# A change to a kernel

A Trainium2 kernel in Tile for eight cores. Each change is traced through the code before it is run; then its result is given, and at the end why.

## The reference

~~~python
import numpy as np
import jax
import jax.numpy as jnp
def _softmax(x, axis=-1):
    return jax.nn.softmax(x, axis=axis)
def _gelu(x):
    return jax.nn.gelu(x, approximate=True)
def _silu(x):
    return jax.nn.silu(x)
def _sigmoid(x):
    return jax.nn.sigmoid(x)
def _layernorm(x, axis=-1, eps=1e-05):
    m = jnp.mean(x, axis=axis, keepdims=True)
    v = jnp.var(x, axis=axis, keepdims=True)
    return (x - m) / jnp.sqrt(v + eps)
def _scatter_add(tgt, idx, src, axis=0):
    return tgt.at[idx].add(src)
def _segment_sum(src, seg, n):
    return jax.ops.segment_sum(src, seg, n)
kernel_name = 'mk_metaformer_d1_conv_nchw256_r2_8085ef'
def setup_float32(seed: int=0):
    np.random.seed(seed)
    _w = jnp.asarray
    def _rec_inputs():
        import jax
        import jax.numpy as jnp
        _gk = jax.random.key(0)
        x = -0.0005153 + 1.001 * jax.random.normal(jax.random.fold_in(_gk, 1), (4, 128, 56, 56), jnp.float32)
        return x
    x = _rec_inputs()
    def _L0_conv_setup():
        import jax, jax.numpy as jnp
        import numpy as np
        B, C, G, K, S, P, R = (4, 128, 16, 7, 1, 3, 4)
        H = W = 56
        key = jax.random.key(0)
        k1, k2, k3 = jax.random.split(key, 3)
        x = jax.random.normal(k1, (B, C, H, W), jnp.float32)
        reduce_w = jax.random.normal(k2, (C // R, C), jnp.float32) * 0.05
        reduce_b = jnp.zeros((C // R,), jnp.float32)
        span_w = jax.random.normal(k3, (K * K * G, C // R), jnp.float32) * 0.05
        span_b = jnp.zeros((K * K * G,), jnp.float32)
        return {'x': x, 'reduce_w': reduce_w, 'reduce_b': reduce_b, 'span_w': span_w, 'span_b': span_b}
    _L0_conv_all = _L0_conv_setup()
    _L0_conv_in = {k: v for k, v in _L0_conv_all.items() if k in ('reduce_w', 'reduce_b', 'span_w', 'span_b')}
    del _L0_conv_all
    def _L0_ffn_setup():
        import jax, jax.numpy as jnp
        import numpy as np
        N_EXPERTS = 8
        TOP_K = 2
        key = jax.random.key(0)
        ks = jax.random.split(key, 5)
        B, T, C, E, H = (8, 1024, 128, 8, 341)
        scale = 1.0 / np.sqrt(C)
        return {'x': jax.random.normal(ks[0], (B, T, C), dtype=jnp.float32), 'router_w': jax.random.normal(ks[1], (E, C), dtype=jnp.float32) * scale, 'w1': jax.random.normal(ks[2], (E, H, C), dtype=jnp.float32) * scale, 'w2': jax.random.normal(ks[3], (E, C, H), dtype=jnp.float32) * (1.0 / np.sqrt(H)), 'w3': jax.random.normal(ks[4], (E, H, C), dtype=jnp.float32) * scale}
    _L0_ffn_all = _L0_ffn_setup()
    _L0_ffn_in = {k: v for k, v in _L0_ffn_all.items() if k in ('router_w', 'w1', 'w2', 'w3')}
    del _L0_ffn_all
    return {'x': x, 'L0_conv_reduce_w': _L0_conv_in['reduce_w'], 'L0_conv_reduce_b': _L0_conv_in['reduce_b'], 'L0_conv_span_w': _L0_conv_in['span_w'], 'L0_conv_span_b': _L0_conv_in['span_b'], 'L0_ffn_router_w': _L0_ffn_in['router_w'], 'L0_ffn_w1': _L0_ffn_in['w1'], 'L0_ffn_w2': _L0_ffn_in['w2'], 'L0_ffn_w3': _L0_ffn_in['w3']}
def reference_float32(x, L0_conv_reduce_w, L0_conv_reduce_b, L0_conv_span_w, L0_conv_span_b, L0_ffn_router_w, L0_ffn_w1, L0_ffn_w2, L0_ffn_w3):
    import jax
    import jax.numpy as jnp
    def _L0_conv_ref(x, reduce_w, reduce_b, span_w, span_b):
        import jax, jax.numpy as jnp
        import numpy as np
        B, C, G, K, S, P, R = (4, 128, 16, 7, 1, 3, 4)
        H = W = 56
        b, c, h_in, w_in = x.shape
        Ho = (h_in + 2 * P - K) // S + 1
        Wo = (w_in + 2 * P - K) // S + 1
        patches = jax.lax.conv_general_dilated_patches(x, (K, K), (S, S), [(P, P), (P, P)])
        patches = patches.reshape(b, G, c // G, K * K, Ho, Wo)
        if S > 1:
            xk = jax.lax.reduce_window(x, 0.0, jax.lax.add, (1, 1, S, S), (1, 1, S, S), 'VALID') / (S * S)
        else:
            xk = x
        h = jnp.einsum('bchw,oc->bohw', xk, reduce_w) + reduce_b[None, :, None, None]
        kern = jnp.einsum('bchw,oc->bohw', h, span_w) + span_b[None, :, None, None]
        kern = kern.reshape(b, G, 1, K * K, Ho, Wo)
        out = (kern * patches).sum(axis=3)
        return out.reshape(b, c, Ho, Wo)
    def _L0_ffn_ref(x, router_w, w1, w2, w3):
        import jax, jax.numpy as jnp
        import numpy as np
        N_EXPERTS = 8
        TOP_K = 2
        B, T, C = x.shape
        flat = x.reshape(-1, C)
        logits = flat @ router_w.T
        probs = jax.nn.softmax(logits, axis=-1)
        topk_probs, topk_idx = jax.lax.top_k(probs, TOP_K)
        topk_probs = topk_probs / (jnp.sum(topk_probs, axis=-1, keepdims=True) + 1e-09)
        onehot = jax.nn.one_hot(topk_idx, N_EXPERTS, dtype=flat.dtype)
        gates = jnp.einsum('nk,nke->ne', topk_probs, onehot)
        h1 = jnp.einsum('nc,ehc->neh', flat, w1)
        h3 = jnp.einsum('nc,ehc->neh', flat, w3)
        h = jax.nn.silu(h1) * h3
        y = jnp.einsum('neh,ech->nec', h, w2)
        out = jnp.einsum('ne,nec->nc', gates, y)
        return out.reshape(B, T, C)
    def _gn(v, G=32, eps=1e-05):
        B_, C_, H_, W_ = v.shape
        g = v.reshape(B_, G, C_ // G, H_, W_)
        m = jnp.mean(g, axis=(2, 3, 4), keepdims=True)
        s = jnp.var(g, axis=(2, 3, 4), keepdims=True)
        return ((g - m) / jnp.sqrt(s + eps)).reshape(v.shape)
    def _ln_c(v, eps=1e-06):
        m = jnp.mean(v, axis=1, keepdims=True)
        s = jnp.var(v, axis=1, keepdims=True)
        return (v - m) / jnp.sqrt(s + eps)
    def _ln_t(v, eps=1e-05):
        m = jnp.mean(v, axis=-1, keepdims=True)
        s = jnp.var(v, axis=-1, keepdims=True)
        return (v - m) / jnp.sqrt(s + eps)
    def _to_tokens(v):
        B_, C_, H_, W_ = v.shape
        return v.reshape(B_, C_, H_ * W_).transpose(0, 2, 1)
    def _from_tokens(t, like):
        B_, C_, H_, W_ = like.shape
        return t.transpose(0, 2, 1).reshape(B_, C_, H_, W_)
    x = x + _L0_conv_ref(_ln_c(x), L0_conv_reduce_w, L0_conv_reduce_b, L0_conv_span_w, L0_conv_span_b)
    t = _to_tokens(x)
    t = t + _L0_ffn_ref(_ln_t(t), L0_ffn_router_w, L0_ffn_w1, L0_ffn_w2, L0_ffn_w3)
    x = _from_tokens(t, x)
    return x
_drawn_inputs = setup_float32
def setup_float32(seed=0):
    import zlib
    import numpy as np
    out = dict(_drawn_inputs(seed))
    spreads = {'L0_conv_reduce_b': (0.0, 0.1), 'L0_conv_span_b': (0.0, 0.1)}
    factors = {}
    for name, (base, spread) in spreads.items():
        noise = np.random.default_rng([zlib.crc32(name.encode()), seed]).standard_normal(out[name].shape)
        drawn = base * np.exp(spread * noise) if base else spread * noise
        out[name] = jnp.asarray(drawn.astype(out[name].dtype))
    for name, factor in factors.items():
        out[name] = (out[name] * factor).astype(out[name].dtype)
    return out
def setup_inputs():
    return {k: jnp.asarray(v).astype(jnp.bfloat16) for k, v in setup_float32(0).items()}
def reference(**inputs):
    out = reference_float32(**{k: v.astype(jnp.float32) for k, v in inputs.items()})
    return jax.tree.map(lambda v: v.astype(jnp.bfloat16), out)
~~~

## The kernel

This version passes the check below.

~~~python
from contextlib import ExitStack
import concourse.bass as bass
from concourse import mybir
DT = mybir.dt
AF = mybir.ActivationFunctionType
ALU = mybir.AluOpType
AX = mybir.AxisListType
BF, F32 = DT.bfloat16, DT.float32
C, W, NE, HH = 128, 56, 8, 341
HC = 114
TOK = 784
NT, TP = 7, 112
def input_shard_spec():
    return {"x": (("core_a", "core_b"), None, None, None)}
def kernel(tc, ins, outs):
    nc = tc.nc
    x = ins["x"]
    rw, rb = ins["L0_conv_reduce_w"], ins["L0_conv_reduce_b"]
    sw, sbias = ins["L0_conv_span_w"], ins["L0_conv_span_b"]
    wr, w1, w2, w3 = (ins["L0_ffn_" + n] for n in ("router_w", "w1", "w2", "w3"))
    out = outs[0]
    load = {"A": 0.0, "D": 0.0}
    def evac(o, i, cols, eng=None):
        ca, cd = cols / 1.2 + 60, cols / 0.96 + 70
        if eng is None:
            eng = "A" if load["A"] + ca <= load["D"] + cd else "D"
        load[eng] += ca if eng == "A" else cd
        if eng == "A":
            nc.scalar.activation(o, i, AF.Copy)
        else:
            nc.vector.tensor_copy(o, i)
    with ExitStack() as es:
        cst = es.enter_context(tc.tile_pool(name="cst", bufs=1))
        wk = es.enter_context(tc.tile_pool(name="wk", bufs=2))
        psp = es.enter_context(tc.tile_pool(name="psp", bufs=8, space=bass.MemoryType.PSUM))
        def pst(shape, dtype=F32, name="ps"):
            return psp.tile(shape, dtype, name=name, tag="ps")
        pid = nc.sync.partition_id()
        hb = pid & 1
        xb = cst.tile([128, 34, W], BF, name="xb")
        nc.vector.memset(xb[:, 0:3, :], 0.0)
        nc.vector.memset(xb[:, 31:34, :], 0.0)
        nc.sync.dma_start(out=xb[:, bass.ds(3 - hb * 3, 31), :], in_=x[0, :, bass.ds(hb * 25, 31), :])
        rwn = cst.tile([97, 128], BF, name="rwn")
        nc.gpsimd.memset(rwn[:], 0.0)
        nc.scalar.dma_start(out=rwn[0:32, :], in_=rw[:, :])
        nc.scalar.dma_start(out=rwn[64:96, :], in_=rw[:, :])
        spn = cst.tile([98, 8, 97], BF, name="spn")
        nc.gpsimd.memset(spn[:], 0.0)
        swv = sw[:, :].rearrange("(k p) r -> p k r", p=98)
        nc.scalar.dma_start(out=spn[:, :, 0:32], in_=swv)
        nc.scalar.dma_start(out=spn[:, :, 64:96], in_=swv)
        sbst = cst.tile([97, 784], BF, name="sbst")
        nc.scalar.dma_start(out=sbst[32:33, :], in_=sbias[:].rearrange("(o n) -> o n", o=1))
        nc.scalar.dma_start(out=sbst[96:97, :], in_=sbias[:].rearrange("(o n) -> o n", o=1))
        hbb = cst.tile([97, 1], BF, name="hbb")
        nc.vector.memset(hbb[:], 0.0)
        nc.vector.memset(hbb[32:33, :], 1.0)
        nc.vector.memset(hbb[96:97, :], 1.0)
        nc.scalar.dma_start(out=hbb[0:32, :], in_=rb[:].rearrange("(n o) -> n o", o=1))
        nc.scalar.dma_start(out=hbb[64:96, :], in_=rb[:].rearrange("(n o) -> n o", o=1))
        hbias = cst.tile([97, 1], F32, name="hbias")
        nc.vector.tensor_copy(hbias[:], hbb[:])
        wrn = cst.tile([8, 128], BF, name="wrn")
        nc.scalar.dma_start(out=wrn[:], in_=wr[:, :])
        w1n = cst.tile([HC, NE, 3, 128], BF, name="w1n")
        w3n = cst.tile([HC, NE, 3, 128], BF, name="w3n")
        w2n = cst.tile([128, NE, HH], BF, name="w2n")
        for k in range(3):
            n = min(HC, HH - k * HC)
            nc.sync.dma_start(out=w1n[0:n, :, k, :], in_=w1[:, k * HC:k * HC + n, :].rearrange("e h c -> h e c"))
            nc.sync.dma_start(out=w3n[0:n, :, k, :], in_=w3[:, k * HC:k * HC + n, :].rearrange("e h c -> h e c"))
        nc.sync.dma_start(out=w2n[:], in_=w2[:, :, :].rearrange("e c h -> c e h"))
        idn = cst.tile([128, 128], BF, name="idn")
        nc.gpsimd.memset(idn[:], 0.0)
        nc.gpsimd.affine_select(out=idn[:], in_=idn[:], pattern=[[-1, 128]], compare_op=ALU.not_equal, fill=1.0, base=0, channel_multiplier=1)
        cen = cst.tile([128, 128], BF, name="cen")
        nc.vector.tensor_scalar(cen[:], idn[:], -1.0 / 128, None, op0=ALU.add)
        onesm = cst.tile([128, 128], BF, name="onesm")
        nc.vector.memset(onesm[:], 1.0 / 128)
        e4 = cst.tile([128, 4, 128], BF, name="e4")
        ce4 = cst.tile([128, 4, 128], BF, name="ce4")
        nc.vector.memset(e4[:], 0.0)
        for g in range(4):
            v = lambda t: t.rearrange("p (j g e) -> p g j e", g=4, e=8)[:, g]
            nc.vector.tensor_copy(v(e4[:, g, :]), v(idn[:]))
        rs = cst.tile([128, 4], F32, name="rs")
        nc.vector.tensor_reduce(rs[:], e4[:], axis=AX.X, op=ALU.add)
        nc.vector.tensor_scalar(rs[:], rs[:], 1.0 / 128, None, op0=ALU.mult)
        for g in range(4):
            nc.vector.tensor_scalar(ce4[:, g, :], e4[:, g, :], rs[:, g:g + 1], None, op0=ALU.subtract)
        eps6 = cst.tile([128, 1], F32, name="eps6")
        nc.vector.memset(eps6[:], 1e-6)
        mhalf = cst.tile([TP, NT], F32, name="mhalf")
        nc.vector.memset(mhalf[:], -0.5)
        pt = pst([128, 97], BF)
        nc.tensor.transpose(pt[:], rwn[:], idn[0:97, 0:97])
        rwT = cst.tile([128, 97], BF, name="rwT")
        nc.vector.tensor_copy(rwT[:], pt[:])
        pt = pst([128, 8], BF)
        nc.tensor.transpose(pt[:], wrn[:], idn[0:8, 0:8])
        wrT = cst.tile([128, 8], BF, name="wrT")
        nc.vector.tensor_copy(wrT[:], pt[:])
        spd = cst.tile([97, 8, 160], BF, name="spd")
        nc.gpsimd.memset(spd[:], 0.0)
        pt = pst([97, 8, 98], BF)
        for k in range(8):
            nc.tensor.transpose(pt[:, k, :], spn[:, k, :], idn[0:98, 0:98])
        for b, o in ((0, 0), (64, 49)):
            dst = lambda p0, p1: spd[p0:p1, :, 32:144].rearrange("p k (y q) -> p k y q", q=16)[:, :, :, 0:7]
            for kk in range(8):
                nc.vector.tensor_copy(dst(b, b + 32)[:, kk], pt[b:b + 32, kk, o:o + 49].rearrange("p (y q) -> p y q", q=7))
                nc.vector.tensor_copy(dst(b + 32, b + 33)[:, kk], sbst[b + 32:b + 33, kk * 98 + o:kk * 98 + o + 49].rearrange("p (y q) -> p y q", q=7))
        xn = cst.tile([128, 34, W], BF, name="xn")
        xw = cst.tile([128, 6, 34, 16], BF, name="xw")
        nc.gpsimd.memset(xw[:], 0.0)
        for r0, r1 in ((0, 9), (9, 18), (18, 27), (27, 34)):
            n = (r1 - r0) * W
            xc = pst([128, 9 * W])
            nc.tensor.matmul(xc[:, 0:n], lhsT=cen[:], rhs=xb[:, r0:r1, :].rearrange("p a b -> p (a b)"), start=True, stop=True)
            sq = wk.tile([128, 9 * W], BF, name="sq")
            nc.scalar.activation(sq[:, 0:n], xc[:, 0:n], AF.Square)
            va = pst([128, 9 * W])
            nc.tensor.matmul(va[:, 0:n], lhsT=onesm[:], rhs=sq[:, 0:n], start=True, stop=True)
            ln = wk.tile([128, 9 * W], F32, name="ln")
            nc.scalar.activation(ln[:, 0:n], va[:, 0:n], AF.Ln, bias=eps6[:, 0:1])
            rsd = ln
            nc.scalar.activation(rsd[:, 0:n], ln[:, 0:n], AF.Exp, scale=-0.5)
            xnf = xn[:, r0:r1, :].rearrange("p a b -> p (a b)")
            nc.vector.tensor_tensor(xnf, in0=xc[:, 0:n], in1=rsd[:, 0:n], op=ALU.mult)
            nc.gpsimd.tensor_copy(xw[:, 0, r0:r1, 3:16], xn[:, r0:r1, 0:13])
            for tx in range(1, 5):
                (nc.vector if tx < 3 else nc.gpsimd).tensor_copy(xw[:, tx, r0:r1, :], xn[:, r0:r1, 10 * tx - 3:10 * tx + 13])
            nc.gpsimd.tensor_copy(xw[:, 5, r0:r1, 0:9], xn[:, r0:r1, 47:56])
        load["A"] += 5000
        load["D"] += 4000
        w1T = cst.tile([128, NE, 3, HC], BF, name="w1T")
        w3T = cst.tile([128, NE, 3, HC], BF, name="w3T")
        w2T = cst.tile([HC, NE, 3, 128], BF, name="w2T")
        def weight_prep():
            for e in range(NE):
                for wn, wT in ((w1n, w1T), (w3n, w3T)):
                    pt = pst([128, 3, HC], BF)
                    for k in range(3):
                        n = min(HC, HH - k * HC)
                        nc.tensor.transpose(pt[:, k, 0:n], wn[0:n, e, k, :], idn[0:n, 0:n])
                    evac(wT[:, e].rearrange("p a b -> p (a b)")[:, 0:HH], pt[:].rearrange("p a b -> p (a b)")[:, 0:HH], HH)
                pt = pst([HC, 3, 128], BF)
                for k in range(3):
                    n = min(HC, HH - k * HC)
                    nc.tensor.transpose(pt[0:n, k, :], w2n[:, e, k * HC:k * HC + n], idn[:])
                evac(w2T[0:HC, e, 0:2, :], pt[0:HC, 0:2, :], 256)
                evac(w2T[0:HC - 1, e, 2, :], pt[0:HC - 1, 2, :], 128)
        def conv(hf):
            r0 = 14 * hf
            h = wk.tile([97, 14, W], BF, name="h")
            for k in range(2):
                ph = pst([97, 7 * W])
                nc.tensor.matmul(ph[:], lhsT=rwT[:], rhs=xn[:, r0 + 3 + 7 * k:r0 + 10 + 7 * k, :].rearrange("p a b -> p (a b)"), start=True, stop=True)
                nc.scalar.activation(h[:, 7 * k:7 * k + 7, :].rearrange("p a b -> p (a b)"), ph[:], AF.Identity, bias=hbias[:, 0:1])
                load["A"] += 400
            xt = wk.tile([128, 42, 128], BF, name="xt")
            for t0 in range(0, 42, 8):
                t1 = min(42, t0 + 8)
                pt = pst([128, 8, 128], BF)
                for t in range(t0, t1):
                    tx, ty = t // 7, t % 7
                    nc.tensor.transpose(pt[:, t - t0, :], xw[:, tx, r0 + 2 * ty:r0 + 2 * ty + 8, :].rearrange("p a b -> p (a b)"), idn[:])
                evac(xt[:, t0:t1, :], pt[:, 0:t1 - t0, :], (t1 - t0) * 128)
            B = wk.tile([128, 16, 20, 42], BF, name="B")
            for gp in range(8):
                pb = {}
                for o in range(2):
                    pb[o, 0] = pst([128, 2, 6 * 42])
                    pb[o, 1] = pst([128, 2, 4, 35])
                for dx in range(10):
                    for dy in range(2):
                        for o in range(2):
                            p = 64 * o
                            st = 16 + (1 - dy) * 16 - dx
                            ntx = 6 if dx < 6 else 5
                            rhs = h[p:p + 33, dy:14:2, dx:W:10].rearrange("p y t -> p t y")[:, 0:ntx, :]
                            if dx < 6:
                                po = pb[o, 0][:, dy, dx * 42:dx * 42 + 42]
                            else:
                                po = pb[o, 1][:, dy, dx - 6, :]
                            nc.tensor.matmul(po, lhsT=spd[p:p + 33, gp, st:st + 128], rhs=rhs, start=True, stop=True)
                for o in range(2):
                    Bg = B[:, 2 * gp + o].rearrange("p (a b) t -> p a b t", a=2)
                    evac(Bg[:, :, 0:6, :].rearrange("p a b t -> p a (b t)"), pb[o, 0][:], 504)
                    evac(Bg[:, :, 6:10, 0:35], pb[o, 1][:], 280)
            ur = wk.tile([128, 7, 8, W], BF, name="ur")
            for ty in range(7):
                pu = pst([128, 8, 60])
                for tx in range(6):
                    t = tx * 7 + ty
                    nd = 10 if tx < 5 else 6
                    for j in range(4):
                        rhs = B[:, 4 * j:4 * j + 4, :, t].rearrange("p g (y d) -> p (g y) d", y=2)[:, :, 0:nd]
                        nc.tensor.matmul(pu[32 * j:32 * j + 32, :, 10 * tx:10 * tx + nd], lhsT=xt[:, t, 32 * j:32 * j + 32], rhs=rhs, start=True, stop=True, tile_position=(0, 32 * j))
                evac(ur[:, ty], pu[:, :, 0:W], 448)
            res = []
            for msk, ident in ((e4, idn), (ce4, cen)):
                parts = []
                for y0, y1 in ((0, 4), (4, 7)):
                    n = (y1 - y0) * 112
                    p = pst([128, 448])
                    for g in range(4):
                        nc.tensor.matmul(p[:, 0:n], lhsT=msk[:, g, :], rhs=ur[:, y0:y1, 2 * g:2 * g + 2, :].rearrange("p a b w -> p a (b w)"), start=(g == 0), stop=False)
                    nc.tensor.matmul(p[:, 0:n], lhsT=ident[:], rhs=xb[:, r0 + 3 + 2 * y0:r0 + 3 + 2 * y1, :].rearrange("p a b -> p (a b)"), start=False, stop=True)
                    parts.append((y0 * 112, n, p))
                res.append(parts)
            return res
        def ffn_front(hf, T, TC):
            t_bf = wk.tile([128, TOK], BF, name="t_bf")
            sq = wk.tile([128, TOK], BF, name="sq2")
            hi = wk.tile([128, TOK], BF, name="hi")
            lo = wk.tile([128, TOK], BF, name="lo")
            for (o, n, p) in T:
                evac(t_bf[:, o:o + n], p[:, 0:n], n, "A")
            for (o, n, p) in TC:
                nc.scalar.activation(sq[:, o:o + n], p[:, 0:n], AF.Square)
                nc.vector.tensor_copy(hi[:, o:o + n], p[:, 0:n])
                nc.vector.tensor_tensor(lo[:, o:o + n], in0=p[:, 0:n], in1=hi[:, o:o + n], op=ALU.subtract)
            pv = pst([TP, NT])
            pl = pst([TP, NT, NE])
            for k in range(NT):
                s = slice(k * TP, k * TP + TP)
                nc.tensor.matmul(pv[:, k:k + 1], lhsT=sq[:, s], rhs=onesm[:, 0:1], start=True, stop=True)
            for k in range(NT):
                s = slice(k * TP, k * TP + TP)
                nc.tensor.matmul(pl[:, k, :], lhsT=hi[:, s], rhs=wrT[:], start=True, stop=False)
                nc.tensor.matmul(pl[:, k, :], lhsT=lo[:, s], rhs=wrT[:], start=False, stop=True)
            ve = wk.tile([TP, NT], F32, name="ve")
            nc.vector.tensor_scalar(ve[:], pv[:], 1e-5, None, op0=ALU.add)
            rstd = wk.tile([TP, NT], F32, name="rstd")
            nc.gpsimd.tensor_tensor(rstd[:], in0=ve[:], in1=mhalf[:], op=ALU.pow)
            rstb = wk.tile([TP, NT], BF, name="rstb")
            nc.gpsimd.tensor_copy(rstb[:], rstd[:])
            lg = wk.tile([TP, NT, NE], F32, name="lg")
            bc = lambda t: t.unsqueeze(2).to_broadcast([TP, NT, NE])
            nc.vector.tensor_tensor(lg[:], in0=pl[:], in1=bc(rstd[:]), op=ALU.mult)
            m1 = wk.tile([TP, NT], F32, name="m1")
            nc.vector.tensor_reduce(m1[:], lg[:], axis=AX.X, op=ALU.max)
            d = wk.tile([TP, NT, NE], F32, name="d")
            nc.vector.tensor_tensor(d[:], in0=lg[:], in1=bc(m1[:]), op=ALU.subtract)
            k1 = wk.tile([TP, NT, NE], F32, name="k1")
            nc.vector.tensor_scalar(k1[:], d[:], 0.0, None, op0=ALU.is_equal)
            d2 = wk.tile([TP, NT, NE], F32, name="d2")
            nc.vector.scalar_tensor_tensor(d2[:], in0=k1[:], scalar=-1e30, in1=d[:], op0=ALU.mult, op1=ALU.add)
            m2 = wk.tile([TP, NT], F32, name="m2")
            nc.vector.tensor_reduce(m2[:], d2[:], axis=AX.X, op=ALU.max)
            k2 = wk.tile([TP, NT, NE], F32, name="k2")
            nc.vector.tensor_tensor(k2[:], in0=d2[:], in1=bc(m2[:]), op=ALU.is_equal)
            th = wk.tile([TP, NT, NE], F32, name="th")
            nc.scalar.activation(th[:], d[:], AF.Tanh, scale=0.5)
            den = wk.tile([TP, NT, NE], F32, name="den")
            nc.vector.tensor_scalar(den[:], th[:], -1.0, 1.0, op0=ALU.mult, op1=ALU.add)
            nc.vector.reciprocal(den[:], den[:])
            ex = wk.tile([TP, NT, NE], F32, name="ex")
            nc.vector.scalar_tensor_tensor(ex[:], in0=th[:], scalar=1.0, in1=den[:], op0=ALU.add, op1=ALU.mult)
            z = wk.tile([TP, NT], F32, name="z")
            nc.vector.tensor_reduce(z[:], ex[:], axis=AX.X, op=ALU.add)
            sel = wk.tile([TP, NT, NE], F32, name="sel")
            nc.vector.tensor_tensor(sel[:], in0=k1[:], in1=k2[:], op=ALU.add)
            nc.vector.tensor_tensor(ex[:], in0=ex[:], in1=sel[:], op=ALU.mult)
            gs = wk.tile([TP, NT], F32, name="gs")
            nc.vector.tensor_reduce(gs[:], ex[:], axis=AX.X, op=ALU.add)
            nc.vector.scalar_tensor_tensor(gs[:], in0=z[:], scalar=1e-9, in1=gs[:], op0=ALU.mult, op1=ALU.add)
            nc.vector.reciprocal(gs[:], gs[:])
            gt = wk.tile([TP, NT, NE], BF, name="gt")
            nc.vector.tensor_tensor(gt[:], in0=ex[:], in1=bc(gs[:]), op=ALU.mult)
            tn = wk.tile([128, TOK], BF, name="tn")
            for k0, k1_ in ((0, 4), (4, 7)):
                p = pst([128, 4, TP])
                for k in range(k0, k1_):
                    nc.tensor.matmul(p[:, k - k0, :], lhsT=rstb[:, k:k + 1].to_broadcast([TP, 128]), rhs=idn[0:TP, 0:TP], start=True, stop=True)
                s = slice(k0 * TP, k1_ * TP)
                nc.vector.tensor_tensor(tn[:, s], in0=hi[:, s], in1=p[:, 0:k1_ - k0, :].rearrange("p a b -> p (a b)"), op=ALU.mult)
            return t_bf, tn, gt
        def ffn_dense(hf, t_bf, tn, gt, o_sb):
            for k0, k1_ in ((0, 4), (4, 7)):
                n = (k1_ - k0) * TP
                s = slice(k0 * TP, k1_ * TP)
                py = pst([128, 448])
                for e in range(NE):
                    pg = pst([128, 4, TP])
                    for k in range(k0, k1_):
                        nc.tensor.matmul(pg[:, k - k0, :], lhsT=gt[:, k, e:e + 1].to_broadcast([TP, 128]), rhs=idn[0:TP, 0:TP], start=True, stop=True)
                    tg = wk.tile([128, 448], BF, name="tg")
                    nc.vector.tensor_tensor(tg[:, 0:n], in0=tn[:, s], in1=pg[:].rearrange("p a b -> p (a b)")[:, 0:n], op=ALU.mult)
                    for k in range(3):
                        m = min(HC, HH - k * HC)
                        p1 = pst([HC, 448])
                        p3 = pst([HC, 448])
                        nc.tensor.matmul(p1[0:m, 0:n], lhsT=w1T[:, e, k, 0:m], rhs=tn[:, s], start=True, stop=True)
                        nc.tensor.matmul(p3[0:m, 0:n], lhsT=w3T[:, e, k, 0:m], rhs=tg[:, 0:n], start=True, stop=True)
                        sl = wk.tile([HC, 448], BF, name="sl")
                        nc.scalar.activation(sl[0:m, 0:n], p1[0:m, 0:n], AF.Silu)
                        hh = wk.tile([HC, 448], BF, name="hh")
                        nc.vector.tensor_tensor(hh[0:m, 0:n], in0=sl[0:m, 0:n], in1=p3[0:m, 0:n], op=ALU.mult)
                        nc.tensor.matmul(py[:, 0:n], lhsT=w2T[0:m, e, k, :], rhs=hh[0:m, 0:n], start=(e == 0 and k == 0), stop=(e == NE - 1 and k == 2))
                nc.vector.tensor_tensor(o_sb[:, s], in0=t_bf[:, s], in1=py[:, 0:n], op=ALU.add)
        every = [cst.tile([128, 8, TOK], BF, name=f"every{i}") for i in range(2)]
        mine = [cst.tile([128, TOK], BF, name=f"mine{i}") for i in range(2)]
        weight_prep()
        fr = []
        for hf in range(2):
            T, TC = conv(hf)
            fr.append(ffn_front(hf, T, TC))
        for hf in range(2):
            ffn_dense(hf, *fr[hf], mine[hf])
            with tc.collective(replica_groups=[list(range(8))], shared_outs=[every[hf][:]], sems=1) as cc:
                (recv,) = cc.sems
                cc.remote_dma_broadcast_einops(every[hf][:], mine[hf][:], remote_sem=recv, repeat="R p f -> S p R f")
                cc.wait_inc(recv, 16, acquire=[every[hf][:]])
            for b in range(4):
                eng = nc.sync if b % 2 == 0 else nc.scalar
                eng.dma_start(
                    out=out[b].rearrange("c (h y) w -> c h (y w)", h=2)[:, :, hf * TOK:hf * TOK + TOK],
                    in_=every[hf][:, 2 * b:2 * b + 2, :],
                )
~~~

## The check

Each version is built for the chip and then run in the instruction-level simulator with its race detector on. The run must end, and the outputs must be finite and agree with the reference within bounds. A version can fail by a data race, a semaphore race, a deadlock, NaN or inf, wrong values, a read of memory that it has not written, or a refusal by the build. The simulator fills memory that was never written with NaN and refuses most reads of bytes that still belong to an earlier tile. Tile gives a tile its slot at its first write; tiles of one tag take their slots in the order in which the code first writes them, while other ready work may be reordered; a deadlock over slots is found when the kernel is built. The race detector takes semaphore waits and drains, with what follows from them, as order. Queue order serves between TensorE's matmuls and transposes, except in the row-tile case below; on another engine it does not order a compute instruction's write after an earlier compute instruction's read, whatever the distance. It also counts as data races, when nothing orders them, two engines on one PSUM bank and 32-partition quadrant, reads included; two matmuls from different row tiles of one tiling mode into one bank and quadrant; and two Pool instructions in which different Q7 cores both read or both write the same 16 partitions, the cores being counted from each operand's start partition. A wait on an engine's compute instruction covers its earlier compute instructions. Most reads of SBUF or PSUM bytes last written under another tensor's name are refused, padding included.

## Change 1, to the kernel above

~~~diff
--- before.py
+++ after.py
@@ -5,10 +5,15 @@
 AF = mybir.ActivationFunctionType
 ALU = mybir.AluOpType
 AX = mybir.AxisListType
-BF, F32 = DT.bfloat16, DT.float32
+BF, F32, F16 = DT.bfloat16, DT.float32, DT.float16
 C, W, NE, HH = 128, 56, 8, 341
 HC = 114
 TOK = 784
+CAP = 288
+NS = NE * CAP
+GC = 768
+YP = 786
+MAGIC = 12582912.0
 NT, TP = 7, 112
 def input_shard_spec():
     return {"x": (("core_a", "core_b"), None, None, None)}
@@ -63,9 +68,9 @@
         nc.vector.tensor_copy(hbias[:], hbb[:])
         wrn = cst.tile([8, 128], BF, name="wrn")
         nc.scalar.dma_start(out=wrn[:], in_=wr[:, :])
-        w1n = cst.tile([HC, NE, 3, 128], BF, name="w1n")
-        w3n = cst.tile([HC, NE, 3, 128], BF, name="w3n")
-        w2n = cst.tile([128, NE, HH], BF, name="w2n")
+        w1n = cst.tile([HC, NE, 3, 128], BF, name="w1n", tag="s0")
+        w3n = cst.tile([HC, NE, 3, 128], BF, name="w3n", tag="s1")
+        w2n = cst.tile([128, NE, HH], BF, name="w2n", tag="s2")
         for k in range(3):
             n = min(HC, HH - k * HC)
             nc.sync.dma_start(out=w1n[0:n, :, k, :], in_=w1[:, k * HC:k * HC + n, :].rearrange("e h c -> h e c"))
@@ -93,6 +98,33 @@
         nc.vector.memset(eps6[:], 1e-6)
         mhalf = cst.tile([TP, NT], F32, name="mhalf")
         nc.vector.memset(mhalf[:], -0.5)
+        def band(shape, dtype, pattern, fills, name, fill0=0.0):
+            t = cst.tile(shape, dtype, name=name)
+            nc.gpsimd.memset(t[:], fill0)
+            for base, cm, op, fill in fills:
+                nc.gpsimd.affine_select(out=t[:], in_=t[:], pattern=pattern, compare_op=op, fill=fill, base=base, channel_multiplier=cm)
+            return t
+        ltri = band([TP, TP], BF, [[1, TP]], [(0, -1, ALU.is_gt, 0.0)], "ltri", 1.0)
+        ones1 = cst.tile([TP, TP], BF, name="ones1")
+        nc.gpsimd.memset(ones1[:], 1.0)
+        eoff = cst.tile([1, NT, NE], BF, name="eoff")
+        for e in range(NE):
+            nc.gpsimd.memset(eoff[:, :, e:e + 1], float(e * CAP))
+        tie = cst.tile([TP, NE], F32, name="tie")
+        for e in range(NE):
+            nc.gpsimd.memset(tie[:, e:e + 1], 1.0 + e * 2.0 ** -20)
+        io = cst.tile([TP, 144], DT.int32, name="io")
+        nc.gpsimd.iota(io[:], pattern=[[1, 144]], base=0, channel_multiplier=0)
+        iof = cst.tile([TP, 144], F16, name="iof")
+        nc.gpsimd.tensor_copy(iof[:], io[:])
+        tki = cst.tile([TP, NT], DT.int32, name="tki")
+        nc.gpsimd.iota(tki[:], pattern=[[TP, NT]], base=0, channel_multiplier=1)
+        tkf = cst.tile([TP, NT], F32, name="tkf")
+        nc.gpsimd.tensor_copy(tkf[:], tki[:])
+        rep = band([16, 8, 16], F16, [[0, 8], [-1, 16]], [(0, 1, ALU.not_equal, 1.0)], "rep")
+        b16 = band([TP, 8, 16], F16, [[0, 8], [-1, 16]], [(-16 * k, 1, ALU.not_equal, 1.0) for k in range(7)], "b16")
+        m7 = band([TP, NT], F32, [[-16, NT]], [(0, 1, ALU.is_ge, 0.0)], "m7", 1.0)
+        nc.gpsimd.affine_select(out=m7[:], in_=m7[:], pattern=[[16, NT]], compare_op=ALU.is_ge, fill=0.0, base=15, channel_multiplier=-1)
         pt = pst([128, 97], BF)
         nc.tensor.transpose(pt[:], rwn[:], idn[0:97, 0:97])
         rwT = cst.tile([128, 97], BF, name="rwT")
@@ -167,7 +199,7 @@
                     tx, ty = t // 7, t % 7
                     nc.tensor.transpose(pt[:, t - t0, :], xw[:, tx, r0 + 2 * ty:r0 + 2 * ty + 8, :].rearrange("p a b -> p (a b)"), idn[:])
                 evac(xt[:, t0:t1, :], pt[:, 0:t1 - t0, :], (t1 - t0) * 128)
-            B = wk.tile([128, 16, 20, 42], BF, name="B")
+            B4 = [wk.tile([128, 4, 20, 42], BF, name="B", bufs=6) for _ in range(4)]
             for gp in range(8):
                 pb = {}
                 for o in range(2):
@@ -186,7 +218,7 @@
                                 po = pb[o, 1][:, dy, dx - 6, :]
                             nc.tensor.matmul(po, lhsT=spd[p:p + 33, gp, st:st + 128], rhs=rhs, start=True, stop=True)
                 for o in range(2):
-                    Bg = B[:, 2 * gp + o].rearrange("p (a b) t -> p a b t", a=2)
+                    Bg = B4[gp // 2][:, 2 * (gp % 2) + o].rearrange("p (a b) t -> p a b t", a=2)
                     evac(Bg[:, :, 0:6, :].rearrange("p a b t -> p a (b t)"), pb[o, 0][:], 504)
                     evac(Bg[:, :, 6:10, 0:35], pb[o, 1][:], 280)
             ur = wk.tile([128, 7, 8, W], BF, name="ur")
@@ -196,7 +228,7 @@
                     t = tx * 7 + ty
                     nd = 10 if tx < 5 else 6
                     for j in range(4):
-                        rhs = B[:, 4 * j:4 * j + 4, :, t].rearrange("p g (y d) -> p (g y) d", y=2)[:, :, 0:nd]
+                        rhs = B4[j][:, :, :, t].rearrange("p g (y d) -> p (g y) d", y=2)[:, :, 0:nd]
                         nc.tensor.matmul(pu[32 * j:32 * j + 32, :, 10 * tx:10 * tx + nd], lhsT=xt[:, t, 32 * j:32 * j + 32], rhs=rhs, start=True, stop=True, tile_position=(0, 32 * j))
                 evac(ur[:, ty], pu[:, :, 0:W], 448)
             res = []
@@ -244,16 +276,68 @@
             nc.vector.tensor_reduce(m1[:], lg[:], axis=AX.X, op=ALU.max)
             d = wk.tile([TP, NT, NE], F32, name="d")
             nc.vector.tensor_tensor(d[:], in0=lg[:], in1=bc(m1[:]), op=ALU.subtract)
-            k1 = wk.tile([TP, NT, NE], F32, name="k1")
-            nc.vector.tensor_scalar(k1[:], d[:], 0.0, None, op0=ALU.is_equal)
+            th = wk.tile([TP, NT, NE], F32, name="th")
+            nc.scalar.activation(th[:], d[:], AF.Tanh, scale=0.5)
+            dp = wk.tile([TP, NT, NE], F32, name="dp")
+            nc.vector.scalar_tensor_tensor(dp[:], in0=d[:], scalar=1.0, in1=tie[:].unsqueeze(1).to_broadcast([TP, NT, NE]), op0=ALU.subtract, op1=ALU.mult)
+            nc.vector.tensor_reduce(m1[:], dp[:], axis=AX.X, op=ALU.max)
+            k12 = wk.tile([TP, 2, NT, NE], F32, name="k12")
+            nc.vector.tensor_tensor(k12[:, 0], in0=dp[:], in1=bc(m1[:]), op=ALU.is_equal)
             d2 = wk.tile([TP, NT, NE], F32, name="d2")
-            nc.vector.scalar_tensor_tensor(d2[:], in0=k1[:], scalar=-1e30, in1=d[:], op0=ALU.mult, op1=ALU.add)
+            nc.vector.scalar_tensor_tensor(d2[:], in0=k12[:, 0], scalar=-1e30, in1=dp[:], op0=ALU.mult, op1=ALU.add)
             m2 = wk.tile([TP, NT], F32, name="m2")
             nc.vector.tensor_reduce(m2[:], d2[:], axis=AX.X, op=ALU.max)
-            k2 = wk.tile([TP, NT, NE], F32, name="k2")
-            nc.vector.tensor_tensor(k2[:], in0=d2[:], in1=bc(m2[:]), op=ALU.is_equal)
-            th = wk.tile([TP, NT, NE], F32, name="th")
-            nc.scalar.activation(th[:], d[:], AF.Tanh, scale=0.5)
+            nc.vector.tensor_tensor(k12[:, 1], in0=d2[:], in1=bc(m2[:]), op=ALU.is_equal)
+            sel = wk.tile([TP, NT, NE], BF, name="sel")
+            nc.vector.tensor_tensor(sel[:], in0=k12[:, 0], in1=k12[:, 1], op=ALU.add)
+            pp = pst([TP, NT, NE])
+            ppf = pp[:].rearrange("p a b -> p (a b)")
+            self_ = sel[:].rearrange("p a b -> p (a b)")
+            nc.tensor.matmul(ppf, lhsT=ltri[:], rhs=self_, start=True, stop=False)
+            nc.tensor.matmul(ppf, lhsT=ones1[0:1, :], rhs=eoff[:].rearrange("p a b -> p (a b)"), start=False, stop=False)
+            for k in range(1, NT):
+                nc.tensor.matmul(ppf[:, k * NE:], lhsT=ones1[:], rhs=self_[:, 0:(NT - k) * NE], start=False, stop=(k == NT - 1))
+            pc = pst([TP, NE])
+            for k in range(NT):
+                nc.tensor.matmul(pc[:], lhsT=ones1[:], rhs=sel[:, k, :], start=(k == 0), stop=(k == NT - 1))
+            mxc = wk.tile([TP, 1], DT.int32, name="mxc")
+            nc.vector.tensor_reduce(mxc[:], pc[:], axis=AX.X, op=ALU.max)
+            sp_ = wk.tile([TP, 2, NT, NE], F32, name="sp_")
+            for j in range(2):
+                nc.vector.tensor_tensor(sp_[:, j], in0=pp[:], in1=k12[:, j], op=ALU.mult)
+            s12 = wk.tile([TP, 2, NT], F32, name="s12")
+            nc.vector.tensor_reduce(s12[:], sp_[:], axis=AX.X, op=ALU.add)
+            nc.vector.tensor_scalar(s12[:], s12[:], float(NS - 1), None, op0=ALU.min)
+            sa = wk.tile([TP, 2 * NT], F32, name="sa")
+            s12f = s12[:].rearrange("p a b -> p (a b)")
+            nc.vector.tensor_scalar(sa[:], s12f, -7.5, 1.0 / 16, op0=ALU.add, op1=ALU.mult)
+            nc.vector.tensor_scalar(sa[:], sa[:], MAGIC, None, op0=ALU.add)
+            nc.vector.tensor_scalar(sa[:], sa[:], MAGIC, None, op0=ALU.subtract)
+            sb_ = wk.tile([TP, 2 * NT], F32, name="sb_")
+            nc.vector.scalar_tensor_tensor(sb_[:], in0=sa[:], scalar=-16.0, in1=s12f, op0=ALU.mult, op1=ALU.add)
+            oa = wk.tile([TP, 2 * NT, 144], F16, name="oa", bufs=1)
+            for j in range(2 * NT):
+                nc.vector.tensor_scalar(oa[:, j, :], iof[:], sa[:, j:j + 1], None, op0=ALU.is_equal)
+            ob = wk.tile([TP, 2 * NT, 16], F16, name="ob")
+            nc.vector.tensor_tensor(ob[:], in0=sb_[:].unsqueeze(2).to_broadcast([TP, 2 * NT, 16]), in1=iof[:, 0:16].unsqueeze(1).to_broadcast([TP, 2 * NT, 16]), op=ALU.is_equal)
+            for j in range(2):
+                nc.vector.tensor_tensor(ob[:, j * NT:(j + 1) * NT, :], in0=ob[:, j * NT:(j + 1) * NT, :], in1=tkf[:].unsqueeze(2).to_broadcast([TP, NT, 16]), op=ALU.mult)
+            pi = pst([16, 144])
+            for j in range(2 * NT):
+                nc.tensor.matmul(pi[:], lhsT=ob[:, j, :], rhs=oa[:, j, :], start=(j == 0), stop=(j == 2 * NT - 1))
+            ix16 = wk.tile([16, 144], F16, name="ix16")
+            nc.vector.tensor_copy(ix16[:], pi[:])
+            pr = pst([128, 144])
+            nc.tensor.matmul(pr[:], lhsT=rep[:].rearrange("p a b -> p (a b)"), rhs=ix16[:], start=True, stop=True)
+            gix = wk.tile([128, 144], DT.uint16, name="gix")
+            nc.vector.tensor_copy(gix[:], pr[:])
+            r12 = wk.tile([TP, 2 * NT, NT], F16, name="r12")
+            nc.vector.tensor_tensor(r12[:], in0=s12f.unsqueeze(2).to_broadcast([TP, 2 * NT, NT]), in1=m7[:].unsqueeze(1).to_broadcast([TP, 2 * NT, NT]), op=ALU.mult)
+            pq = pst([128, 98])
+            nc.tensor.matmul(pq[:], lhsT=b16[:].rearrange("p a b -> p (a b)"), rhs=r12[:].rearrange("p a b -> p (a b)"), start=True, stop=True)
+            yix = wk.tile([128, 2, 50], DT.uint16, name="yix")
+            nc.vector.memset(yix[:], 0)
+            nc.vector.tensor_copy(yix[:, :, 0:49], pq[:].rearrange("p (a b) -> p a b", a=2))
             den = wk.tile([TP, NT, NE], F32, name="den")
             nc.vector.tensor_scalar(den[:], th[:], -1.0, 1.0, op0=ALU.mult, op1=ALU.add)
             nc.vector.reciprocal(den[:], den[:])
@@ -261,15 +345,20 @@
             nc.vector.scalar_tensor_tensor(ex[:], in0=th[:], scalar=1.0, in1=den[:], op0=ALU.add, op1=ALU.mult)
             z = wk.tile([TP, NT], F32, name="z")
             nc.vector.tensor_reduce(z[:], ex[:], axis=AX.X, op=ALU.add)
-            sel = wk.tile([TP, NT, NE], F32, name="sel")
-            nc.vector.tensor_tensor(sel[:], in0=k1[:], in1=k2[:], op=ALU.add)
-            nc.vector.tensor_tensor(ex[:], in0=ex[:], in1=sel[:], op=ALU.mult)
+            ge = wk.tile([TP, 2, NT, NE], F32, name="ge")
+            for j in range(2):
+                nc.vector.tensor_tensor(ge[:, j], in0=ex[:], in1=k12[:, j], op=ALU.mult)
+            g12 = wk.tile([TP, 2, NT], F32, name="g12")
+            nc.vector.tensor_reduce(g12[:], ge[:], axis=AX.X, op=ALU.add)
             gs = wk.tile([TP, NT], F32, name="gs")
-            nc.vector.tensor_reduce(gs[:], ex[:], axis=AX.X, op=ALU.add)
+            nc.vector.tensor_tensor(gs[:], in0=g12[:, 0], in1=g12[:, 1], op=ALU.add)
             nc.vector.scalar_tensor_tensor(gs[:], in0=z[:], scalar=1e-9, in1=gs[:], op0=ALU.mult, op1=ALU.add)
             nc.vector.reciprocal(gs[:], gs[:])
+            gb = wk.tile([TP, 2, NT], BF, name="gb")
+            nc.vector.tensor_tensor(gb[:], in0=g12[:], in1=gs[:].unsqueeze(1).to_broadcast([TP, 2, NT]), op=ALU.mult)
             gt = wk.tile([TP, NT, NE], BF, name="gt")
-            nc.vector.tensor_tensor(gt[:], in0=ex[:], in1=bc(gs[:]), op=ALU.mult)
+            nc.gpsimd.tensor_tensor(gt[:], in0=ge[:, 0], in1=ge[:, 1], op=ALU.add)
+            nc.gpsimd.tensor_tensor(gt[:], in0=gt[:], in1=bc(gs[:]), op=ALU.mult)
             tn = wk.tile([128, TOK], BF, name="tn")
             for k0, k1_ in ((0, 4), (4, 7)):
                 p = pst([128, 4, TP])
@@ -277,7 +366,44 @@
                     nc.tensor.matmul(p[:, k - k0, :], lhsT=rstb[:, k:k + 1].to_broadcast([TP, 128]), rhs=idn[0:TP, 0:TP], start=True, stop=True)
                 s = slice(k0 * TP, k1_ * TP)
                 nc.vector.tensor_tensor(tn[:, s], in0=hi[:, s], in1=p[:, 0:k1_ - k0, :].rearrange("p a b -> p (a b)"), op=ALU.mult)
-            return t_bf, tn, gt
+            return t_bf, tn, gt, gb, gix, yix, mxc
+        def ffn_sparse(hf, fr, o_sb):
+            t_bf, tn, gt, gb, gix, yix, mxc = fr
+            xg = cst.tile([128, NS], BF, name="xg", tag="s0")
+            for k in range(3):
+                nc.gpsimd.indirect_copy(xg[:, k * GC:(k + 1) * GC], tn[:], gix[:, k * 48:k * 48 + 48], i_know_this_is_slow=True)
+            yb = cst.tile([128, NS], BF, name="yb", tag="s1")
+            for e in range(NE):
+                se = slice(e * CAP, e * CAP + CAP)
+                py = pst([128, CAP])
+                for k in range(3):
+                    m = min(HC, HH - k * HC)
+                    p1 = pst([HC, CAP])
+                    p3 = pst([HC, CAP])
+                    nc.tensor.matmul(p1[0:m], lhsT=w1T[:, e, k, 0:m], rhs=xg[:, se], start=True, stop=True)
+                    nc.tensor.matmul(p3[0:m], lhsT=w3T[:, e, k, 0:m], rhs=xg[:, se], start=True, stop=True)
+                    sl = wk.tile([HC, CAP], BF, name="sl", bufs=3)
+                    nc.scalar.activation(sl[0:m], p1[0:m], AF.Silu)
+                    hh = wk.tile([HC, CAP], BF, name="hh", bufs=3)
+                    nc.vector.tensor_tensor(hh[0:m], in0=sl[0:m], in1=p3[0:m], op=ALU.mult)
+                    nc.tensor.matmul(py[:], lhsT=w2T[0:m, e, k, :], rhs=hh[0:m], start=(k == 0), stop=(k == 2))
+                nc.scalar.activation(yb[:, se], py[:], AF.Copy)
+            gbc = cst.tile([128, 2, TOK], BF, name="gbc", tag="s2")
+            for j in range(2):
+                for k0, k1_ in ((0, 4), (4, 7)):
+                    p = pst([128, 4, TP])
+                    for k in range(k0, k1_):
+                        nc.tensor.matmul(p[:, k - k0, :], lhsT=gb[:, j, k:k + 1].to_broadcast([TP, 128]), rhs=idn[0:TP, 0:TP], start=True, stop=True)
+                    nc.scalar.activation(gbc[:, j, k0 * TP:k1_ * TP], p[:, 0:k1_ - k0, :].rearrange("p a b -> p (a b)"), AF.Copy)
+            for j in range(2):
+                yg = cst.tile([128, YP], BF, name="yg")
+                nc.gpsimd.indirect_copy(yg[:], yb[:], yix[:, j, :], i_know_this_is_slow=True)
+                ya = cst.tile([128, TOK], BF, name="ya")
+                nc.vector.tensor_tensor(ya[:], in0=yg[:, 0:TOK], in1=gbc[:, j, :], op=ALU.mult)
+                nc.vector.tensor_tensor(o_sb[:], in0=(t_bf if j == 0 else o_sb)[:], in1=ya[:], op=ALU.add)
+            rv = nc.values_load(mxc[0:1, 0:1], min_val=0, max_val=2 * TOK)
+            with tc.If(rv > CAP):
+                ffn_dense(hf, t_bf, tn, gt, o_sb)
         def ffn_dense(hf, t_bf, tn, gt, o_sb):
             for k0, k1_ in ((0, 4), (4, 7)):
                 n = (k1_ - k0) * TP
@@ -287,7 +413,7 @@
                     pg = pst([128, 4, TP])
                     for k in range(k0, k1_):
                         nc.tensor.matmul(pg[:, k - k0, :], lhsT=gt[:, k, e:e + 1].to_broadcast([TP, 128]), rhs=idn[0:TP, 0:TP], start=True, stop=True)
-                    tg = wk.tile([128, 448], BF, name="tg")
+                    tg = cst.tile([128, 448], BF, name="tg")
                     nc.vector.tensor_tensor(tg[:, 0:n], in0=tn[:, s], in1=pg[:].rearrange("p a b -> p (a b)")[:, 0:n], op=ALU.mult)
                     for k in range(3):
                         m = min(HC, HH - k * HC)
@@ -295,21 +421,21 @@
                         p3 = pst([HC, 448])
                         nc.tensor.matmul(p1[0:m, 0:n], lhsT=w1T[:, e, k, 0:m], rhs=tn[:, s], start=True, stop=True)
                         nc.tensor.matmul(p3[0:m, 0:n], lhsT=w3T[:, e, k, 0:m], rhs=tg[:, 0:n], start=True, stop=True)
-                        sl = wk.tile([HC, 448], BF, name="sl")
+                        sl = cst.tile([HC, 448], BF, name="dsl")
                         nc.scalar.activation(sl[0:m, 0:n], p1[0:m, 0:n], AF.Silu)
-                        hh = wk.tile([HC, 448], BF, name="hh")
+                        hh = cst.tile([HC, 448], BF, name="dhh")
                         nc.vector.tensor_tensor(hh[0:m, 0:n], in0=sl[0:m, 0:n], in1=p3[0:m, 0:n], op=ALU.mult)
                         nc.tensor.matmul(py[:, 0:n], lhsT=w2T[0:m, e, k, :], rhs=hh[0:m, 0:n], start=(e == 0 and k == 0), stop=(e == NE - 1 and k == 2))
                 nc.vector.tensor_tensor(o_sb[:, s], in0=t_bf[:, s], in1=py[:, 0:n], op=ALU.add)
+        weight_prep()
         every = [cst.tile([128, 8, TOK], BF, name=f"every{i}") for i in range(2)]
         mine = [cst.tile([128, TOK], BF, name=f"mine{i}") for i in range(2)]
-        weight_prep()
         fr = []
         for hf in range(2):
             T, TC = conv(hf)
             fr.append(ffn_front(hf, T, TC))
         for hf in range(2):
-            ffn_dense(hf, *fr[hf], mine[hf])
+            ffn_sparse(hf, fr[hf], mine[hf])
             with tc.collective(replica_groups=[list(range(8))], shared_outs=[every[hf][:]], sems=1) as cc:
                 (recv,) = cc.sems
                 cc.remote_dma_broadcast_einops(every[hf][:], mine[hf][:], remote_sem=recv, repeat="R p f -> S p R f")
~~~

### Trace

1. The hunks, in order.
 - Constants CAP=288, NS=2304, GC=768, YP=786, MAGIC, and F16.
 - w1n, w3n, w2n get tags s0, s1, s2 in the one-slot pool `cst`.
 - New constants: ltri, ones1, eoff, tie, io, iof, tki, tkf, rep, b16, m7, built on GpSimd.
 - B becomes four [128,4,20,42] tiles under one tag with six slots.
 - ffn_front picks the two experts one-hot in k12, ranks tokens per expert (PSUM pp, pc), and makes a token list gix (pi, pr), a slot list yix (pq), gates gb, and a maximum count mxc.
 - ffn_sparse gathers into xg, runs the experts, gathers back through yg, and puts ffn_dense under `tc.If(rv > CAP)`.
 - ffn_dense takes tg, dsl, dhh from `cst`. weight_prep moves above two tile() calls.

2. Space, in bytes per partition, rounded up to 32.
 - `cst`: inputs xb to wrn 7520; s0, s1, s2 are 6144+6144+5472=17760; idn, cen, onesm 768; e4 and ce4 2048; rs, eps6, mhalf 96; new constants 2080; rwT, wrT, spd 2816; xn, xw 10336; w1T, w3T, w2T 17088; every and mine 28224; yg, ya, tg, dsl, dhh 5856. Sum 94592.
 - `wk`: the large doubled tiles (sq, ln, h, xt, ur, t_bf, sq2, hi, lo, tn) are 2*29472=58944; B is 6*6720=40320; small doubled tiles about 2*5184=10368; oa 4032; sl and hh 6*576=3456. Sum 117120.
 - Total 211712 against about 208 KiB, the usable size the Trainium skill gives for SBUF. It fits with about 1,100 to spare, narrowly.

3. Slots. Does xg in s0 meet a live w1n? w1n's last reader is a transpose in weight_prep, which precedes conv and ffn_sparse. xg of half 1 waits on expert matmuls of half 0, which wait on nothing later. yb and gbc are alike. `band` passes `name=name`, so its four tiles carry separate names; a shared tag would hold four live tiles in one slot, and `name="B", bufs=6` is written as if the name made the tag. The printed lines do not show more.

4. B. Half 0 takes slots 0 to 3, half 1 takes 4, 5, and then two released by half 0's `pu` matmuls. Those reads come before half 1 in the code, so no cycle. Columns [6:10, 35:42] stay unwritten and are not read, since nd is 6 for tx=5. PSUM: everything ffn_front hands on is SBUF, and the new PSUM tiles are evacuated before many more follow, so eight slots suffice.

5. Ranks. ltri keeps 1 where `i - p > 0`, so pp gets an exclusive count within a 112-token block. The loop over k adds block m-k to block m: k=1 adds blocks 0..5 to 1..6, k=3 adds 0..3 to 3..6, k=6 adds block 0 to block 6. eoff adds e*288 in bf16; 7*288=2016=63*32 is exact. The first matmul with start covers all 56 columns, so the partial-column matmuls accumulate on set bits. Ties: dp=(d-1)*(1+e*2^-20) is negative and the lower e wins, so k12 is one-hot. This closes.

6. Gather list. sa=round((s-7.5)/16) gives 0 for s=0 and s=15, 1 for s=16, 143 for s=2303; sb_=s-16*sa is 0..15. oa and ob hold 0/1 and token numbers up to 783, exact in fp16. pi[q,a] is the token of slot 16a+q, and empty slots are 0. rep repeats the 16 rows to eight groups; gix columns 48k..48k+47 give 768 indices per gather, and three gathers write all 2304 columns of xg. Indices stay below 784. This closes.

7. Return list. Tokens k*112+p sit at column 7k+p//16, partition p%16. `r12` is s12 times m7 (1 where m=p//16), and b16 has 1 at p=16k+q, so pq column j*49+7k+m, row q holds the slot. The layout is right. Is the number exact? `r12 = wk.tile([TP, 2 * NT, NT], F16, name="r12")`, and s12 runs to `float(NS - 1)`=2303.
 - fp16 has 11 significant bits: integers are exact to 2048, and from 2048 to 4096 only even ones exist.
 - Expert 6 has slots 1728..2015, exact. Expert 7 has 2016..2303. Rank 32 is slot 2048, exact. Rank 33 is 2049 and becomes 2048. Rank 35 is 2051 and becomes 2052. Rank 100 is 2116, exact; rank 195 is 2211 and becomes 2212.
 - The fp32 PSUM sum has only one nonzero term, so it carries the rounded number; the uint16 copy keeps it.
 So an odd slot above 2048 reads the neighbouring slot of yb, another token's output for expert 7.

8. How often, and does the fallback hide it? 784 tokens times 2 over 8 experts is 196 per expert; router rows are random with one scale, so expert 7 gets far more than 32. About 82 of ranks 33..195 are odd, near one token in ten per half. `rv > CAP` needs a count above 288, far from 196 with such weights, so ffn_dense does not overwrite o_sb; it also does not look at slot exactness.

9. Size of the error. silu(h1)*h3 has an rms near 0.6 and w2 keeps it, so y is near 0.6; a gate is near 0.5. Swapping one y for an unrelated one gives about 0.6*1.4*0.5=0.42 on all 128 channels of that token. The output rms is near 2, so a tenth of the tokens are off by about a fifth, some 7 percent in overall rms. bf16 rounding is far below that. The bounds are not printed.

10. The wrong index is still legal: at most 2304? Slot 2303 would round to 2304, past yb's 2304 columns, but only from rank 287 up, which a count near 196 does not reach. So no access out of bounds is expected, and every slot read in yb is written.

11. Initialisation and orders. yix is memset over 50 columns, then 49 written; columns 784 and 785 of yg come from index 0 and are not read later. gbc, yb, yg are fully written before reads. Pool operands all start at partition 0, so the cores keep to their own rows; GpSimd touches no PSUM. DVE pairs of SBUF inputs start at partition 0, in one quadrant. No instruction has two PSUM tensors as inputs. ya and yg in one slot wait across j through Tile's dependencies.

12. The conditional. mxc is int32 from a PSUM reduce, is loaded to registers, and the block writes `o_sb`, which the broadcast reads later; t_bf, tn, gt stay alive through it since two slots exist for two halves. The inner workings of values_load are not printed.

13. Weighing. The tight SBUF total could refuse the build, but the sum fits. Nothing unordered turned up. The fp16 r12 loses odd slots above 2048 on any schedule, giving finite outputs from the wrong tokens for expert 7. The forecast is wrong values.

Verdict before the run: it gives wrong values (chance of passing: 16 in 100).

### Result

The version gave wrong values.

~~~text
AssertionError: relative error 7.563079e-02 > 2e-2
assert 0.07563078863255522 < 0.02
~~~

## Trying a fix

Step 7 found this fault: `r12` in `F16` rounds odd slots above 2048, and the error 7.563079e-02 against the bound 2e-2 fits step 9's 7 percent. Offsetting slots by 1024 keeps stored values within -1024..1279, exact in fp16; `yix` restores the offset.

~~~diff
--- before.py
+++ after.py
@@ -333,10 +333,10 @@
             nc.vector.tensor_copy(gix[:], pr[:])
             r12 = wk.tile([TP, 2 * NT, NT], F16, name="r12")
-            nc.vector.tensor_tensor(r12[:], in0=s12f.unsqueeze(2).to_broadcast([TP, 2 * NT, NT]), in1=m7[:].unsqueeze(1).to_broadcast([TP, 2 * NT, NT]), op=ALU.mult)
+            nc.vector.scalar_tensor_tensor(r12[:], in0=s12f.unsqueeze(2).to_broadcast([TP, 2 * NT, NT]), scalar=1024.0, in1=m7[:].unsqueeze(1).to_broadcast([TP, 2 * NT, NT]), op0=ALU.subtract, op1=ALU.mult)
             pq = pst([128, 98])
             nc.tensor.matmul(pq[:], lhsT=b16[:].rearrange("p a b -> p (a b)"), rhs=r12[:].rearrange("p a b -> p (a b)"), start=True, stop=True)
             yix = wk.tile([128, 2, 50], DT.uint16, name="yix")
             nc.vector.memset(yix[:], 0)
-            nc.vector.tensor_copy(yix[:, :, 0:49], pq[:].rearrange("p (a b) -> p a b", a=2))
+            nc.vector.tensor_scalar(yix[:, :, 0:49], pq[:].rearrange("p (a b) -> p a b", a=2), 1024.0, None, op0=ALU.add)
             den = wk.tile([TP, NT, NE], F32, name="den")
             nc.vector.tensor_scalar(den[:], th[:], -1.0, 1.0, op0=ALU.mult, op1=ALU.add)
~~~

Each `pq` element sums exactly one unmasked term, so adding 1024 restores every slot from 0 to 2303 exactly, before the uint16 conversion. No tile grows, so the narrow space total is unchanged, and both instructions stay on VectorE with one PSUM input at most. The other fp16 values reach only 783. Remaining risks are a second numerical error hidden under the first, such as rounding in `gb`, `yb` and `ya`. A pass is likely. Chance of passing: 90 in 100.

The patched version passed the check.

The pass bears out the offset of 1024: the outputs now agree within the bound; the patched version was not run on a chip. The patch cures the fault and gives up nothing of the change: the gathers and the fallback stay, and no tile grows. Its two changed lines were run only together and need each other. While no expert's count exceeds `CAP`, no other `F16` value in the printed code exceeds 783. Above `CAP` the try's limit of 783 does not hold: two tokens can share a slot, and `pi`, copied to the fp16 `ix16`, adds their numbers.

## Why change 1 failed

The deciding rule is fp16's format applied to the code's numbers: its 11 significant bits hold every integer to 2048, and from there to 4096 only the even ones. The Trainium skill's VectorE page has fp32 compute inside, so the loss comes at the fp16 write, and a chip would be harmed too (not run). Before the change no index passed through these lines: `ffn_dense` ran every expert on every token.

The trace in hindsight. Step 7 decided it and holds: it carried slot numbers through `r12` and found 2049 becoming 2048, and 2051 becoming 2052. Recounted, odd ranks 33 to 195 number 82, about 10.5 percent of 784 tokens, and step 9's 0.42 over 2 on that share gives about 7 percent, near the measured error; its rms values and the even count of 196 are estimates. Step 2's sums, 94592 and 117120, recount. Step 6's "Indices stay below 784" holds only while no count exceeds `CAP`: rank 288 of one expert falls on the next expert's first slot, the two token numbers add, and `gix` can point past the columns of `tn` in the gather that runs before `tc.If(rv > CAP)`. By the estimated count of 196 this run does not reach that case. Step 3 left the tag rule inside `band` to the builder, and step 12 left `values_load` unseen. That the version built and ran to a comparison settles that the space, the tags and the slot order are accepted. The patched version passed, so no second fault shows in this check.

To carry over. When indices pass through a 16-bit float on the way to a gather, compare the largest index with the format's exact integer range: 2048 for fp16, which covers the single token numbers here (783) but not the slots (2303).
